# Rebalancing the end of a DLRM tower kernel: part of the second-to-last block's outer product moves to GpSimd, and the last full MLP group finishes earlier

A Trainium2 kernel in raw Bass, reviewed for correctness before it was run.

## The reference

~~~python
import numpy as np
import jax
import jax.numpy as jnp
def _softmax(x, axis=-1):
    return jax.nn.softmax(x, axis=axis)
def _gelu(x):
    return jax.nn.gelu(x, approximate=True)
def _silu(x):
    return jax.nn.silu(x)
def _sigmoid(x):
    return jax.nn.sigmoid(x)
def _layernorm(x, axis=-1, eps=1e-05):
    m = jnp.mean(x, axis=axis, keepdims=True)
    v = jnp.var(x, axis=axis, keepdims=True)
    return (x - m) / jnp.sqrt(v + eps)
def _scatter_add(tgt, idx, src, axis=0):
    return tgt.at[idx].add(src)
def _segment_sum(src, seg, n):
    return jax.ops.segment_sum(src, seg, n)
kernel_name = 'mk_dlrm_tower_d1_rec_r8_be876a'
def setup_inputs(seed: int=0):
    np.random.seed(seed)
    _w = jnp.asarray
    def _rec_inputs():
        import jax
        import jax.numpy as jnp
        _tk = jax.random.key(seed)
        dense_ctx = jax.random.normal(jax.random.fold_in(_tk, 190), (2048, 16), jnp.float32)
        ids = jnp.stack([jax.random.randint(jax.random.fold_in(_tk, 200 + f), (2048,), 0, v, jnp.int32) for f, v in enumerate([1000, 1250, 1000, 12500, 1000, 1250, 1250, 12500, 1000, 12500, 12500, 12500, 1250, 1250, 12500, 1250])], axis=1)
        tbl_0 = 0.05 * jax.random.normal(jax.random.fold_in(_tk, 500 + 0), (1000, 256), jnp.float32)
        tbl_1 = 0.05 * jax.random.normal(jax.random.fold_in(_tk, 500 + 1), (1250, 256), jnp.float32)
        tbl_2 = 0.05 * jax.random.normal(jax.random.fold_in(_tk, 500 + 2), (1000, 256), jnp.float32)
        tbl_3 = 0.05 * jax.random.normal(jax.random.fold_in(_tk, 500 + 3), (12500, 256), jnp.float32)
        tbl_4 = 0.05 * jax.random.normal(jax.random.fold_in(_tk, 500 + 4), (1000, 256), jnp.float32)
        tbl_5 = 0.05 * jax.random.normal(jax.random.fold_in(_tk, 500 + 5), (1250, 256), jnp.float32)
        tbl_6 = 0.05 * jax.random.normal(jax.random.fold_in(_tk, 500 + 6), (1250, 256), jnp.float32)
        tbl_7 = 0.05 * jax.random.normal(jax.random.fold_in(_tk, 500 + 7), (12500, 256), jnp.float32)
        tbl_8 = 0.05 * jax.random.normal(jax.random.fold_in(_tk, 500 + 8), (1000, 256), jnp.float32)
        tbl_9 = 0.05 * jax.random.normal(jax.random.fold_in(_tk, 500 + 9), (12500, 256), jnp.float32)
        tbl_10 = 0.05 * jax.random.normal(jax.random.fold_in(_tk, 500 + 10), (12500, 256), jnp.float32)
        tbl_11 = 0.05 * jax.random.normal(jax.random.fold_in(_tk, 500 + 11), (12500, 256), jnp.float32)
        tbl_12 = 0.05 * jax.random.normal(jax.random.fold_in(_tk, 500 + 12), (1250, 256), jnp.float32)
        tbl_13 = 0.05 * jax.random.normal(jax.random.fold_in(_tk, 500 + 13), (1250, 256), jnp.float32)
        tbl_14 = 0.05 * jax.random.normal(jax.random.fold_in(_tk, 500 + 14), (12500, 256), jnp.float32)
        tbl_15 = 0.05 * jax.random.normal(jax.random.fold_in(_tk, 500 + 15), (1250, 256), jnp.float32)
        _rk = jax.random.fold_in(_tk, 7)
        W_top1 = 0.125 * jax.random.normal(jax.random.fold_in(_tk, 801), (64, 512), jnp.float32)
        W_top2 = 0.0441942 * jax.random.normal(jax.random.fold_in(_tk, 802), (512, 256), jnp.float32)
        W_top3 = 0.0625 * jax.random.normal(jax.random.fold_in(_tk, 803), (256, 1), jnp.float32)
        b_top1 = jnp.zeros((512,), jnp.float32)
        b_top2 = jnp.zeros((256,), jnp.float32)
        return (dense_ctx, ids, tbl_0, tbl_1, tbl_2, tbl_3, tbl_4, tbl_5, tbl_6, tbl_7, tbl_8, tbl_9, tbl_10, tbl_11, tbl_12, tbl_13, tbl_14, tbl_15, W_top1, b_top1, W_top2, b_top2, W_top3)
    dense_ctx, ids, tbl_0, tbl_1, tbl_2, tbl_3, tbl_4, tbl_5, tbl_6, tbl_7, tbl_8, tbl_9, tbl_10, tbl_11, tbl_12, tbl_13, tbl_14, tbl_15, W_top1, b_top1, W_top2, b_top2, W_top3 = _rec_inputs()
    def _L0_rec_setup():
        import jax, jax.numpy as jnp
        import numpy as np
        B, F, E = (512, 16, 256)
        N_LAYERS = 3
        key = jax.random.key(seed)
        k1, k2, k3 = jax.random.split(key, 3)
        x = jax.random.normal(k1, (B, F, E), dtype=jnp.float32)
        Ws = jax.random.normal(k2, (N_LAYERS, F, F * F), dtype=jnp.float32) * 0.05
        bs = jax.random.normal(k3, (N_LAYERS, F), dtype=jnp.float32) * 0.05
        return {'x': x, 'Ws': Ws, 'bs': bs}
    _L0_rec_all = _L0_rec_setup()
    _L0_rec_in = {k: v for k, v in _L0_rec_all.items() if k in ('Ws', 'bs')}
    del _L0_rec_all
    return {'dense_ctx': dense_ctx, 'ids': ids, 'tbl_0': tbl_0, 'tbl_1': tbl_1, 'tbl_2': tbl_2, 'tbl_3': tbl_3, 'tbl_4': tbl_4, 'tbl_5': tbl_5, 'tbl_6': tbl_6, 'tbl_7': tbl_7, 'tbl_8': tbl_8, 'tbl_9': tbl_9, 'tbl_10': tbl_10, 'tbl_11': tbl_11, 'tbl_12': tbl_12, 'tbl_13': tbl_13, 'tbl_14': tbl_14, 'tbl_15': tbl_15, 'W_top1': W_top1, 'b_top1': b_top1, 'W_top2': W_top2, 'b_top2': b_top2, 'W_top3': W_top3, 'L0_rec_Ws': _L0_rec_in['Ws'], 'L0_rec_bs': _L0_rec_in['bs']}
def reference(dense_ctx, ids, tbl_0, tbl_1, tbl_2, tbl_3, tbl_4, tbl_5, tbl_6, tbl_7, tbl_8, tbl_9, tbl_10, tbl_11, tbl_12, tbl_13, tbl_14, tbl_15, W_top1, b_top1, W_top2, b_top2, W_top3, L0_rec_Ws, L0_rec_bs):
    import jax
    import jax.numpy as jnp
    def _L0_rec_ref(x, Ws, bs):
        import jax, jax.numpy as jnp
        import numpy as np
        B, F, E = (512, 16, 256)
        N_LAYERS = 3
        B_, F_, E_ = x.shape
        n_layers = Ws.shape[0]
        xk = x
        outs = []
        for i in range(n_layers):
            z = jnp.einsum('bfe,bge->bfge', x, xk).reshape(B_, F_ * F_, E_)
            z = jnp.swapaxes(z, 1, 2)
            z = jnp.einsum('bcl,oc->bol', z, Ws[i]) + bs[i][None, :, None]
            z = jax.nn.relu(z)
            z = jnp.sum(z, axis=-1)
            outs.append(z)
            xk = jnp.broadcast_to(z[:, :, None], (B_, F_, E_))
        return jnp.concatenate(outs, axis=1)
    e = jnp.stack([tbl_0[ids[:, 0]], tbl_1[ids[:, 1]], tbl_2[ids[:, 2]], tbl_3[ids[:, 3]], tbl_4[ids[:, 4]], tbl_5[ids[:, 5]], tbl_6[ids[:, 6]], tbl_7[ids[:, 7]], tbl_8[ids[:, 8]], tbl_9[ids[:, 9]], tbl_10[ids[:, 10]], tbl_11[ids[:, 11]], tbl_12[ids[:, 12]], tbl_13[ids[:, 13]], tbl_14[ids[:, 14]], tbl_15[ids[:, 15]]], axis=1)
    z = _L0_rec_ref(e, L0_rec_Ws, L0_rec_bs)
    z = z.reshape(z.shape[0], -1)
    h = jnp.concatenate([z, dense_ctx], axis=1)
    h = jnp.maximum(h @ W_top1 + b_top1, 0.0)
    h = jnp.maximum(h @ W_top2 + b_top2, 0.0)
    y = h @ W_top3
    return y
_drawn_inputs = setup_inputs
def setup_inputs(seed=0):
    import zlib
    import numpy as np
    out = dict(_drawn_inputs(seed))
    spreads = {'b_top1': (0.0, 2.0), 'b_top2': (0.0, 2.0)}
    factors = {'dense_ctx': 8.0}
    for name, (base, spread) in spreads.items():
        noise = np.random.default_rng([zlib.crc32(name.encode()), seed]).standard_normal(out[name].shape)
        drawn = base * np.exp(spread * noise) if base else spread * noise
        out[name] = jnp.asarray(drawn.astype(out[name].dtype))
    for name, factor in factors.items():
        out[name] = (out[name] * factor).astype(out[name].dtype)
    return out
~~~

## The kernel before

This version passed the check below.

Parts that the change does not touch are left out, as marked.

~~~python
from contextlib import ExitStack
import numpy as np
import concourse.bass as bass
from concourse import mybir
F32 = mybir.dt.float32
I32 = mybir.dt.int32
U32 = mybir.dt.uint32
ALU = mybir.AluOpType
ACT = mybir.ActivationFunctionType
P = 128
NF = 16
E = 256
HALVES = 2
NL = 3
NQ = 4
QF = NF // NQ
GROUPS = 4
GR = P // GROUPS
BANK = 512
BLOCK = QF * QF * P
UNITS = ((1, 0), (2, 0), (2, 1), (3, 0), (3, 1), (3, 2))
NU = len(UNITS)
PARTS = ("u0", "u1", "u2", "sq", "u3", "u4", "u5", "i0", "i1")
PAIRS = (("u0", "u1"), ("u2", "sq"), ("u3", "u4"), ("u5",), ("i0", "i1"))
LAST_PARTS = ("u0", "u1", "u2", "sq", "i0", "u3", "i1", "u4", "u5")
LAST_PAIRS = (("u0", "u1"), ("u2", "sq"), ("i0", "i1"), ("u3", "u4"), ("u5",))
NPARTS, NPAIRS = len(PARTS), len(PAIRS)
TILES = NQ * HALVES
TBANK = {(0, 0): 2, (0, 1): 2, (1, 0): 2, (1, 1): 0, (2, 0): 1, (2, 1): 2, (3, 0): 0, (3, 1): 1}
TFORMER = {(0, 0): (2, 1), (0, 1): (0, 0), (1, 0): (0, 1), (1, 1): (3, 0),
           (2, 0): (3, 1), (2, 1): (1, 0), (3, 0): (1, 1), (3, 1): (2, 0)}
FIRST_TBANK = TBANK | {(0, 0): 0, (0, 1): 1}
FIRST_TFORMER = {(1, 1): (0, 0), (2, 0): (0, 1), (2, 1): (1, 0), (3, 0): (1, 1), (3, 1): (2, 0)}
FIRST_READ = (1, 0)
WARM = {"first": 28, "second": 22, "end": 8}
PROD_RING = 3
INTRA = 6
VECTOR_INNER = (1, 6, 11)
PIECES = 2
OP = NF // PIECES
SLICES = {1: 5, 2: 6}
TURN = ("feat", "mlp_a", "mlp_b", "yt", "mlp_c")
LAST_TURN = ((0, "feat"), (0, "mlp_a"), (0, "yt"), (0, "mlp_b"), (1, "feat"), (0, "mlp_c"), (2, "feat"))
MLP_SLOTS = ("mlp_a", "mlp_b", "mlp_c")
MLP_GROUP = 4
MLP_STEPS = 7
TAIL_GROUPS = (3, 1)
LAST_OP = 4
TAIL_MOVERS = (("scalar",) * 6 + ("vector",),
               ("scalar", "vector", "scalar", "vector", "scalar", "vector", "scalar"))
VECTOR_SUMS = {(2, 2): 4, (1, 1): 10, (1, 2): 8}
def build(nc, tables, ids, w0t, w12t, bias0, bias12, dense, w1, b1, w2, b2, w3,
          identity, sel0, fold, y_out):
    NB = ids.shape[1] // NF
    H1, H2 = w1.shape[1], w2.shape[2]
    M1, M2 = H1 // P, H2 // P
    KH = w1.shape[0]
    ND = dense.shape[0]
    NT = NB // MLP_GROUP - 1
    LAST = NB - 1
    MC = MLP_GROUP * P
    with ExitStack() as ctx:
        def sb(name, shape, dt=F32):
            return ctx.enter_context(nc.sbuf_tensor(name, shape, dt))
        def ps(name, shape):
            return ctx.enter_context(nc.psum_tensor(name, shape, F32))
        def sem(name):
            return ctx.enter_context(nc.semaphore(name))
        x_rows = sb("x_rows", [P, 2, NF, E])
        xt = sb("xt", [P, 2, HALVES, NF, P])
        sq = sb("sq", [P, HALVES, NF * P])
        prod = sb("prod", [P, PROD_RING, HALVES, BLOCK])
        intra = sb("intra", [P, 2, HALVES, 2, INTRA * P])
        relu0 = sb("relu0", [P, 2, BANK])
        zs_sb = sb("zs_sb", [P, P])
        yt_sb = sb("yt_sb", [P, QF, P])
        z_all = sb("z_all", [P, 2, NL, NF])
        y_last = sb("y_last", [P, QF, GROUPS, 2, LAST_OP])
        outer = sb("outer", [P, PIECES, OP, NF * NF])
        feat = sb("feat", [KH, NB * P])
        h1 = sb("h1", [P, M1, MC])
        h2 = sb("h2", [P, M2, MC])
        y_row = sb("y_row", [1, MC])
        zeros = sb("zeros", [P, NF * NF])
        ids_sb = sb("ids_sb", [P, NB * NF], I32)
        w0_sb = sb("w0_sb", [P, HALVES, 2, GR])
        w12_sb = sb("w12_sb", [P, HALVES, GR])
        bias0_sb = sb("bias0_sb", [P, 1])
        bias12_sb = sb("bias12_sb", [P, 2, NF])
        ident = sb("ident", [P, P])
        sel0_sb = sb("sel0_sb", [P, 3, GR])
        fold_sb = sb("fold_sb", [P, NF])
        w1_sb = sb("w1_sb", [KH, H1])
        b1_sb = sb("b1_sb", [P, M1])
        w2_sb = sb("w2_sb", [P, M1, H2])
        b2_sb = sb("b2_sb", [P, M2])
        w3_sb = sb("w3_sb", [P, M2])
        t_ps = ps("t_ps", [P, 3, QF, P])
        z_ps = ps("z_ps", [P, 2, BANK])
        y_ps = ps("y_ps", [P, QF, GROUPS, 2, NF])
        turn_ps = ps("turn_ps", [P, BANK])
        zs_ps = ps("zs_ps", [P, BANK])
# ... lines 103 to 136 left out
        SETUP_LOADS = 6
        MLP_LOADS = 6
        GATHER = 16 * QF
# ... lines 140 to 142 left out
        def pairs_of(b):
            return LAST_PAIRS if b == LAST else PAIRS
        def part(b, name):
            return NPARTS * b + (LAST_PARTS if b == LAST else PARTS).index(name)
        def tbank(b, q, half):
            return (FIRST_TBANK if b == 0 else TBANK)[q, half]
        def copies(b, q, half):
            return tile(b, q, 1 - half if (b, q) == (0, FIRST_READ[0]) else half) + 1
        def weights_of(names):
            return 1 if "sq" in names else 3 - len(names) if len(names) == 1 else 0
        def pair_no(b, k):
            return NPAIRS * b + k
# ... lines 155 to 158 left out
        def unit_part(m):
            return part(m // NU, f"u{m % NU}")
        def vector_sums(b, layer):
            return VECTOR_SUMS.get((NB - b, layer), 0)
        def z_count(b, layer):
            n = 2 * NF * b + NF * layer
            return n - vector_count(b, layer)
        def vector_count(b, layer):
            return sum(n for (back, at), n in VECTOR_SUMS.items() if (NB - back, at) <= (b, layer))
        def slices(b, layer):
            return SLICES[layer] if b < LAST - 1 else 0
        def slice_count(b, layer):
            return sum(slices(back, at) for back in range(b + 1) for at in (1, 2) if (back, at) <= (b, layer))
        def op(b):
            return LAST_OP if b == LAST else OP
        def vector_channels(b):
            return NF - LAST_OP if b == LAST else NF
        def piece(b, layer, o):
            return 2 * PIECES * b + vector_channels(b) // op(b) * (layer - 1) + o // op(b)
        def mlp_slot(frame, kind):
            t, at = divmod(frame - MLP_GROUP - 1, MLP_GROUP)
            s = MLP_SLOTS.index(kind)
            if t < 0 or frame > LAST:
                return None
            if kind == "mlp_c":
                done = t if frame == LAST else t - 1
                return (done, M1 + M2, range(M2)) if done >= 0 and (at == 0 or frame == LAST) else None
            if at < 2:
                return t, 2 * at + s, range(1)
            if frame == LAST:
                return t, M1 + s, range(M1)
            return t, M1 + at - 2, range(M1 // 2 * s, M1 // 2 * (s + 1))
        def ends_step(frame, kind):
            at = mlp_slot(frame, kind)
            return at is not None and at[2].stop in (1, M2 if at[1] == M1 + M2 else M1)
        def has_turn(frame, kind):
            if kind == "feat":
                return 0 <= frame - 2 < NB
            if kind in MLP_SLOTS:
                return ends_step(frame, kind)
            return frame < NB
        def turn(frame, kind):
            order = [(f, k) for f in range(LAST) for k in TURN] + [(LAST + past, k) for past, k in LAST_TURN]
            return sum(has_turn(f, k) for f, k in order[:order.index((frame, kind))])
        def mlp_turn(t, i):
            for frame in range(NB):
                for kind in MLP_SLOTS:
                    if ends_step(frame, kind) and mlp_slot(frame, kind)[:2] == (t, i):
                        return turn(frame, kind)
        def tail_moves(g, i, engine):
            return sum(TAIL_MOVERS[at // MLP_STEPS][at % MLP_STEPS] == engine for at in range(MLP_STEPS * g + i))
        def wait_tail_moved(waiter, g, i):
            engine = TAIL_MOVERS[g][i]
            moved = {"scalar": tail_moved, "vector": vector_moved}[engine]
            waiter.wait_ge(moved, tail_moves(g, i + 1, engine))
        def outer_of(b):
            if b < LAST:
                return outer
            return prod[:, (NU * LAST + 2) % PROD_RING, :, :].rearrange("p k (i n) -> p k i n", n=NF * NF)
        def y_of(b):
            if b < LAST:
                return y_ps
            return t_ps[:, TBANK[2, 1], :, :].rearrange("p f (c l o) -> p f c l o", c=GROUPS, l=2)
        def tail_bank(g, i):
            lo, hi = tail_columns(g)
            n = hi - lo
            if i == M1 + M2:
                at = 0 if g == 0 else MC - n
                return y_ps[0:1, :, :, :, :].rearrange("p f c l o -> p (f c l o)")[:, at:at + n]
            if g == 0 and i == 2:
                return y_ps[:, :, :, :, :].rearrange("p f c l o -> p (f c l o)")[:, 0:n]
            if g == 0 and i < 2:
                return t_ps[:, i, :, :].rearrange("p f s -> p (f s)")[:, 0:n]
            if g == 0:
# ... lines 233 to 240 left out
        def _(sp):
# ... lines 242 to 251 left out
            sp.wait_ge(gathered[0][NQ - 1], GATHER)
            sp.dma_start(feat[KH - ND:KH, :], dense).then_inc(mlp_loaded, 16)
            sp.dma_start(w1_sb[:, :], w1).then_inc(mlp_loaded, 16)
            sp.dma_start(b1_sb[:, :], b1).then_inc(mlp_loaded, 16)
# ... lines 256 to 267 left out
        def _(pool):
            def gather(b, first, last):
# ... lines 270 to 272 left out
                for f in range(first, last):
                    if b >= 2 and (f == first or f % QF == 0):
                        pool.wait_ge(transposed, tile(b - 2, f // QF, 1) + 1)
                    pool.indirect_dma_start(
                        out=x_rows[:, par, f, :], out_offset=None, in_=tables[f],
                        in_offset=bass.IndirectOffsetOnAxis(ap=ids_sb[:, NF * b + f:NF * b + f + 1].bitcast(U32), axis=0),
                    ).then_inc(gathered[par][f // QF], 16)
            def inner_pairs(b, pair, apart):
                pool.wait_ge(copied, tile(b, 2 * pair + 1, 1) + 1)
                pool.wait_ge(contracted, part(b - 1, f"i{pair}") + 1)
                x = xt[:, b % 2, :, 2 * pair * QF:(2 * pair + 2) * QF, :].rearrange("p h (q i) s -> p h q (i s)", i=QF)
                q = 1 if pair == 0 and b in VECTOR_INNER else 0
                for d in apart:
                    at = sum(QF - nearer for nearer in range(1, d)) * P
                    n = (QF - d) * P
                    pool.tensor_tensor(intra[:, pair, :, q:, at:at + n], x[:, :, q:, 0:n],
                                       x[:, :, q:, d * P:d * P + n], ALU.mult).then_inc(intra_done, 1)
            def multiply_last_unit(half):
                q, r = UNITS[NU - 1]
                pool.wait_ge(copied, tile(LAST, q, half) + 1)
                pool.wait_ge(transposed, tile(LAST - 1, NQ - 1, 1) + 1)
                pool.tensor_tensor(
                    last_unit()[:, half, :].rearrange("p (f g s) -> p f g s", f=QF, g=QF),
                    xt[:, LAST % 2, half, q * QF:(q + 1) * QF, :].unsqueeze(2).to_broadcast([P, QF, QF, P]),
                    xt[:, LAST % 2, half, r * QF:(r + 1) * QF, :].unsqueeze(1).to_broadcast([P, QF, QF, P]),
                    ALU.mult).then_inc(pool_multiplied, 1)
            def outer_last(layer):
                if layer == 1:
                    pool.wait_ge(y_copied, 1)
                    pool.wait_ge(z0_moved, NB)
                else:
                    pool.wait_ge(z_ready, z_count(LAST, 1))
                    pool.wait_ge(vector_summed, vector_count(LAST, 1))
                o = NF - LAST_OP
                y = y_last[:, :, :, layer - 1, :].rearrange("p f c o -> p o (f c)")
                pool.tensor_tensor(
                    outer_of(LAST)[:, o // OP, o % OP:o % OP + LAST_OP, :].rearrange("p o (g f) -> p o g f", g=NF),
                    y.unsqueeze(2).to_broadcast([P, LAST_OP, NF, NF]),
                    z_all[:, LAST % 2, layer - 1, :].unsqueeze(1).unsqueeze(3).to_broadcast([P, LAST_OP, NF, NF]),
                    ALU.mult).then_inc(pool_outer, 1)
            pool.wait_ge(ids_first, 16)
            gather(0, 0, 2 * QF)
            gather(0, 2 * QF, 3 * QF)
            pool.wait_ge(transposed, tile(0, 1, 1) + 1)
            gather(0, 3 * QF, NF)
            pool.wait_ge(transposed, tile(0, 2, 1) + 1)
            pool.wait_ge(ids_loaded, 16)
            gather(1, 0, QF)
            pool.wait_ge(transposed, tile(0, 3, 0) + 1)
            gather(1, QF, 2 * QF)
            pool.wait_ge(transposed, tile(0, 3, 1) + 1)
            gather(1, 2 * QF, 3 * QF)
            pool.wait_ge(contracted, part(0, "u2") + 1)
            gather(1, 3 * QF, NF)
            pool.wait_ge(transposed, tile(1, 0, 1) + 1)
            gather(2, 0, QF)
            for b in range(1, LAST):
                inner_pairs(b, 0, (1,))
                gather(b + 1, 4, 7)
                inner_pairs(b, 0, (2,))
                gather(b + 1, 7, 10)
                inner_pairs(b, 0, (3,))
                gather(b + 1, 10, 12)
                inner_pairs(b, 1, (1,))
                gather(b + 1, 12, 15)
                inner_pairs(b, 1, (2,))
                gather(b + 1, 15, NF)
                gather(b + 2, 0, 2)
                inner_pairs(b, 1, (3,))
                gather(b + 2, 2, 4)
            inner_pairs(LAST, 0, (1, 2, 3))
            multiply_last_unit(0)
            inner_pairs(LAST, 1, (1, 2, 3))
            multiply_last_unit(1)
            outer_last(1)
            outer_last(2)
        @block.vector
        def _(dve):
            def multiply(b, u):
                q, r = UNITS[u]
                par = b % 2
                m = NU * b + u
                for half in range(HALVES):
                    if (b, q, half) == (0, *FIRST_READ):
                        dve.wait_ge(transposed, tile(b, q, half) + 1)
                    else:
                        dve.wait_ge(copied, copies(b, q, half))
                    if half == 0 and m >= PROD_RING:
                        dve.wait_ge(contracted, unit_part(m - PROD_RING) + 1)
                    dve.tensor_tensor(
                        prod[:, m % PROD_RING, half, :].rearrange("p (f g s) -> p f g s", f=QF, g=QF),
                        t_ps[:, tbank(b, q, half), :, :].unsqueeze(2).to_broadcast([P, QF, QF, P]),
                        xt[:, par, half, r * QF:(r + 1) * QF, :].unsqueeze(1).to_broadcast([P, QF, QF, P]),
                        ALU.mult).then_inc(multiplied, 1)
            def inner_pairs_first(q):
                dve.wait_ge(copied, tile(0, q, 1) + 1)
                x = xt[:, 0, :, q * QF:(q + 1) * QF, :].rearrange("p h i s -> p h (i s)")
                at = 0
                for d in (1, 2, 3):
                    n = (QF - d) * P
                    dve.tensor_tensor(intra[:, q // 2, :, q % 2, at:at + n], x[:, :, 0:n], x[:, :, d * P:d * P + n],
                                      ALU.mult).then_inc(intra_first, 1)
                    at += n
            def inner_pairs_shared(b):
                if b not in VECTOR_INNER:
                    return
                dve.wait_ge(copied, tile(b, 0, 1) + 1)
                dve.wait_ge(contracted, part(b - 1, "i0") + 1)
                x = xt[:, b % 2, :, 0:QF, :].rearrange("p h i s -> p h (i s)")
                at = 0
                for d in (1, 2, 3):
                    n = (QF - d) * P
                    dve.tensor_tensor(intra[:, 0, :, 0, at:at + n], x[:, :, 0:n], x[:, :, d * P:d * P + n],
                                      ALU.mult).then_inc(intra_shared, 1)
                    at += n
            def outer_piece(b, layer, o):
                if not 0 <= b < NB:
                    return
                n = op(b)
                m = NF - slices(b, layer)
                if m < NF:
                    dve.wait_ge(sliced, slice_count(b, layer))
                else:
                    if layer == 1:
                        dve.wait_ge(z0_moved, b + 1)
                        dve.wait_ge(y_turned, b + 1)
                        if b == LAST:
                            dve.wait_ge(y_copied, 1)
                    if (b, layer) != (LAST, 1):
                        dve.wait_ge(z_ready, z_count(b, layer - 1))
                        dve.wait_ge(vector_summed, vector_count(b, layer - 1))
                y = y_of(b)[:, :, :, layer - 1, o:o + n].rearrange("p f c o -> p o (f c)")
                dve.tensor_tensor(
                    outer_of(b)[:, o // OP, o % OP:o % OP + n, :].rearrange("p o (g f) -> p o g f", g=NF)[:, :, 0:m, :],
                    y.unsqueeze(2).to_broadcast([P, n, m, NF]),
                    z_all[:, b % 2, layer - 1, 0:m].unsqueeze(1).unsqueeze(3).to_broadcast([P, n, m, NF]),
                    ALU.mult).then_inc(outer_done, 1)
            def outer_pieces(b, layer):
                for o in range(0, vector_channels(b), op(b)):
                    outer_piece(b, layer, o)
            def vector_sum(b, layer, first, last):
                dve.wait_ge(zeroed, 1)
                for o in range(first, last):
                    if o < vector_channels(b):
                        dve.wait_ge(outer_done, piece(b, layer, o) + 1)
                    else:
                        dve.wait_ge(pool_outer, layer)
                    dve.scalar_tensor_tensor(
                        outer_of(b)[:, o // OP, o % OP, :], outer_of(b)[:, o // OP, o % OP, :],
                        bias12_sb[:, layer - 1, o:o + 1], zeros[:, :], ALU.add, ALU.max,
                        accum_out=z_all[:, b % 2, layer, o:o + 1]).then_inc(vector_summed, 1)
            def tail_vector_move(g, i):
                lo, hi = tail_columns(g)
                src = tail_bank(g, i)
                dve.wait_ge(tail_ready, MLP_STEPS * g + i + 1)
                if i == M1 + M2:
                    dve.wait_ge(stored, 16 * NT)
                    dve.tensor_copy(y_row[:, lo:hi], src).then_inc(vector_moved, 1)
                    return
                out, bias = (h1[:, i, lo:hi], b1_sb[:, i:i + 1]) if i < M1 else (h2[:, i - M1, lo:hi], b2_sb[:, i - M1:i - M1 + 1])
                dve.tensor_scalar(out, src, bias, 0.0, ALU.add, ALU.max).then_inc(vector_moved, 1)
            dve.memset(zeros[:, :], 0.0).then_inc(zeroed, 1)
            for frame in range(LAST):
                b = frame
# ... lines 437 to 470 left out
        def _(act):
            def copy_tile(b, q, half):
# ... lines 473 to 477 left out
                if (q, half) == (0, 0) and b >= 2:
                    act.wait_ge(multiplied, product(b - 1, 0, 0))
                    act.wait_ge(turn_ready, turn(b - 2, "yt") + 1)
                    if b == 2:
                        act.wait_ge(intra_first, 3 * NQ)
# ... lines 483 to 486 left out
                act.activation(xt[:, b % 2, half, q * QF:(q + 1) * QF, :], t_ps[:, tbank(b, q, half), :, :],
                               ACT.Copy).then_inc(copied, 1)
            def square(b, half):
                if half == 0:
# ... lines 491 to 505 left out
            def move_zs(b):
                if not 0 <= b < NB:
                    return
                act.wait_ge(summed, pair_no(b, NPAIRS - 1) + 1)
                act.activation(zs_sb[:, :], zs_ps[:, 0:P], ACT.Copy).then_inc(zs_moved, 1)
            def move_z0(b):
                if not 0 <= b < NB:
                    return
                act.wait_ge(folded, b + 1)
                act.activation(z_all[:, b % 2, 0, :], zs_ps[:, P:P + NF], ACT.Copy).then_inc(z0_moved, 1)
            def move_yt(b):
                if not b < NB:
                    return
                act.wait_ge(turn_ready, turn(b, "yt") + 1)
                act.activation(yt_sb[:, :, :].rearrange("p f s -> p (f s)"), turn_ps[:, :],
                               ACT.Copy).then_inc(turn_moved, 1)
            def slice_outer(b, layer):
                if b < 0 or slices(b, layer) == 0:
                    return
                if layer == 1:
                    act.wait_ge(z0_moved, b + 1)
                    act.wait_ge(y_turned, b + 1)
                if layer == 2 or b > 0:
                    act.wait_ge(z_ready, z_count(b, layer - 1))
                y = y_ps[:, :, :, layer - 1, :].rearrange("p f c o -> p o (f c)")
                out = outer[:, :, :, :].rearrange("p k i (g f) -> p (k i) g f", g=NF)
                for g in range(NF - slices(b, layer), NF):
                    act.activation(out[:, :, g, :], y, ACT.Copy,
                                   scale=z_all[:, b % 2, layer - 1, g:g + 1]).then_inc(sliced, 1)
            def sum_outer(b, layer, first, last):
                if not 0 <= b < NB:
                    return
                for o in range(first, min(last, NF - vector_sums(b, layer))):
                    if o == first or o % op(b) == 0:
                        act.wait_ge(outer_done, piece(b, layer, o) + 1)
                    act.activation(outer_of(b)[:, o // OP, o % OP, :], outer_of(b)[:, o // OP, o % OP, :], ACT.Relu,
                                   bias=bias12_sb[:, layer - 1, o:o + 1],
                                   accum_out=z_all[:, b % 2, layer, o:o + 1]).then_inc(z_ready, 1)
            def move_feat(b):
                if not 0 <= b < NB:
                    return
                act.wait_ge(turn_ready, turn(b + 2, "feat") + 1)
                act.activation(feat[0:NL * NF, b * P:(b + 1) * P], turn_ps[0:NL * NF, 0:P],
                               ACT.Copy).then_inc(turn_moved, 1)
            def copy_y_last():
                act.wait_ge(y_turned, NB)
                act.activation(y_last[:, :, :, :, :], y_of(LAST)[:, :, :, :, NF - LAST_OP:NF], ACT.Copy).then_inc(y_copied, 1)
            def mlp_move(t, i):
                act.wait_ge(turn_ready, mlp_turn(t, i) + 1)
                if t == 0 and i == 0:
                    act.wait_ge(mlp_loaded, 16 * MLP_LOADS)
                if i < M1:
                    act.activation(h1[:, i, :], turn_ps[:, :], ACT.Relu,
                                   bias=b1_sb[:, i:i + 1]).then_inc(turn_moved, 1)
                elif i < M1 + M2:
                    act.activation(h2[:, i - M1, :], turn_ps[:, :], ACT.Relu,
                                   bias=b2_sb[:, i - M1:i - M1 + 1]).then_inc(turn_moved, 1)
                else:
                    if t > 0:
                        act.wait_ge(stored, 16 * t)
                    act.activation(y_row[:, :], turn_ps[0:1, :], ACT.Copy).then_inc(turn_moved, 1)
            def tail_move(g, i):
                lo, hi = tail_columns(g)
                src = tail_bank(g, i)
                act.wait_ge(tail_ready, MLP_STEPS * g + i + 1)
                if i < M1:
                    act.activation(h1[:, i, lo:hi], src, ACT.Relu,
                                   bias=b1_sb[:, i:i + 1]).then_inc(tail_moved, 1)
                elif i < M1 + M2:
                    act.activation(h2[:, i - M1, lo:hi], src, ACT.Relu,
                                   bias=b2_sb[:, i - M1:i - M1 + 1]).then_inc(tail_moved, 1)
                else:
                    act.activation(y_row[:, lo:hi], src, ACT.Copy).then_inc(tail_moved, 1)
            def mlp_in(frame, kind):
                if ends_step(frame, kind):
                    mlp_move(*mlp_slot(frame, kind)[:2])
            for q, half in ((0, 0), (0, 1), (1, 1), (1, 0), (2, 0)):
                copy_tile(0, q, half)
            act.wait_ge(setup_loaded, 16 * SETUP_LOADS)
            for frame in range(LAST):
                b = frame
                sum_outer(b - 2, 2, OP // 2, OP)
                copy_tile(b, 2, 1)
                rectify(b - 1, 4)
                sum_outer(b - 2, 2, OP, OP + OP // 2)
                move_zs(b - 1)
                sum_outer(b - 2, 2, OP + OP // 2, NF)
                move_z0(b - 1)
                copy_tile(b, 3, 0)
# ... lines 595 to 599 left out
                square(b, 1)
                mlp_in(frame, "mlp_a")
                sum_outer(b - 1, 1, 0, OP // 2)
                copy_tile(b + 1, 0, 0)
                sum_outer(b - 1, 1, OP // 2, OP)
                mlp_in(frame, "mlp_b")
                sum_outer(b - 1, 1, OP, OP + OP // 2)
                sum_outer(b - 1, 1, OP + OP // 2, NF)
                copy_tile(b + 1, 0, 1)
                slice_outer(b - 1, 2)
# ... lines 610 to 613 left out
                move_yt(b)
                sum_outer(b - 1, 2, 0, OP // 2)
                rectify(b, 3)
                mlp_in(frame, "mlp_c")
                copy_tile(b + 1, 2, 0)
            sum_outer(LAST - 2, 2, 4, 8)
            copy_tile(LAST, 2, 1)
            sum_outer(LAST - 2, 2, 8, 12)
            rectify(LAST - 1, 4)
            sum_outer(LAST - 2, 2, 12, 16)
            copy_tile(LAST, 3, 0)
            move_zs(LAST - 1)
            move_feat(LAST - 2)
            rectify(LAST, 0)
            copy_tile(LAST, 3, 1)
            move_z0(LAST - 1)
            square(LAST, 0)
            square(LAST, 1)
            mlp_in(LAST, "mlp_a")
            sum_outer(LAST - 1, 1, 0, 4)
            move_yt(LAST)
            rectify(LAST, 1)
            sum_outer(LAST - 1, 1, 4, 8)
            sum_outer(LAST - 1, 1, 8, 12)
            copy_y_last()
            sum_outer(LAST - 1, 1, 12, 16)
            rectify(LAST, 2)
            rectify(LAST, 3)
            sum_outer(LAST - 1, 2, 0, 2)
            rectify(LAST, 4)
            sum_outer(LAST - 1, 2, 2, 3)
            move_zs(LAST)
            sum_outer(LAST - 1, 2, 3, 4)
            move_z0(LAST)
            sum_outer(LAST - 1, 2, 4, 8)
            sum_outer(LAST - 1, 2, 8, 12)
            mlp_in(LAST, "mlp_b")
            move_feat(LAST - 1)
            sum_outer(LAST, 1, 0, 2)
            sum_outer(LAST, 1, 2, 4)
            sum_outer(LAST, 1, 4, 6)
            tail_move(0, 0)
            tail_move(0, 1)
            tail_move(0, 2)
            tail_move(0, 3)
            mlp_in(LAST, "mlp_c")
            sum_outer(LAST, 2, 0, 2)
            sum_outer(LAST, 2, 2, 4)
            tail_move(0, 4)
            tail_move(0, 5)
            sum_outer(LAST, 2, 4, 6)
            sum_outer(LAST, 2, 6, 8)
            move_feat(LAST)
            tail_move(1, 0)
            tail_move(1, 2)
            tail_move(1, 4)
            tail_move(1, 6)
        @block.tensor
        def _(pe):
            def transpose_tile(b, q, half):
                if not b < NB:
                    return
                par = b % 2
                if half == 0:
                    pe.wait_ge(gathered[par][q], GATHER * (b // 2 + 1))
                fq, fhalf = FIRST_TFORMER.get((q, half), (NQ, 0)) if b == 0 else TFORMER[q, half]
                fb = b if (fq, fhalf) < (q, half) else b - 1
                if fb >= 0:
                    pe.wait_ge(copied, copies(fb, fq, fhalf))
# ... lines 683 to 688 left out
            def contract(b, name):
# ... lines 690 to 694 left out
                m = pair_no(b, k)
                if slot == 0 and m >= 2:
                    pe.wait_ge(rectified, m - 1)
                if name[0] == "i":
                    pair = int(name[1])
                    if b == 0:
                        pe.wait_ge(intra_first, 3 * 2 * (pair + 1))
                    else:
                        pe.wait_ge(intra_done, INTRA * (b - 1) + 3 * (pair + 1))
                    if pair == 0 and b in VECTOR_INNER:
                        pe.wait_ge(intra_shared, 3 * (VECTOR_INNER.index(b) + 1))
                    src = intra[:, pair, :, :, :].rearrange("p h q n -> p h (q n)")
# ... lines 707 to 744 left out
            def form_yt(b):
                if not b < NB:
                    return
                pe.wait_ge(turn_moved, turn(b, "yt"))
                pe.wait_ge(copied, tile(b, 3, 1) + 1)
                for half in range(HALVES):
# ... lines 751 to 755 left out
            def turn_y(b):
                if not 0 <= b < NB:
                    return
                pe.wait_ge(turn_moved, turn(b, "yt") + 1)
                if b == LAST:
                    pe.wait_ge(copied, tile(LAST, 2, 1) + 1)
# ... lines 762 to 764 left out
                for f in range(QF):
                    mm = pe.transpose(y_of(b)[:, f, :, :, :].rearrange("p c l o -> p (c l o)"), yt_sb[:, f, :],
                                      ident[:, :])
                mm.then_inc(y_turned, 1)
            def form_feat(b):
                if not 0 <= b < NB:
                    return
                pe.wait_ge(turn_moved, turn(b + 2, "feat"))
                pe.wait_ge(z_ready, z_count(b, 2))
                if vector_sums(b, 2) > 0:
                    pe.wait_ge(vector_summed, vector_count(b, 2))
# ... lines 776 to 795 left out
            def tail_h1(g, i):
                lo, hi = tail_columns(g)
                if i == 0:
                    pe.wait_ge(turn_moved, turn(LAST + 1 + g, "feat") + 1)
                if g == 0 and i == 0:
                    pe.wait_ge(multiplied, product(LAST, NU - 1, 0))
# ... lines 802 to 819 left out
            def tail_y(g):
# ... lines 821 to 825 left out
                mm.then_inc(tail_ready, 1)
            def mlp_in(frame, kind):
                at = mlp_slot(frame, kind)
                if at is not None:
# ... lines 830 to 843 left out
            for frame in range(LAST):
# ... lines 845 to 869 left out
                contract(b, "i0")
                mlp_in(frame, "mlp_c")
                transpose_tile(b + 1, 2, 0)
                sum_pairs(b, 2)
# ... lines 874 to 883 left out
            transpose_tile(LAST, 3, 1)
            mlp_in(LAST, "mlp_a")
            contract(LAST, "u2")
            form_yt(LAST)
# ... lines 888 to 891 left out
            sum_pairs(LAST, 1)
            contract(LAST, "u3")
            contract(LAST, "i1")
            contract(LAST, "u4")
            sum_pairs(LAST, 2)
            contract(LAST, "u5")
            sum_pairs(LAST, 3)
            sum_pairs(LAST, 4)
            fold_z0(LAST)
            mlp_in(LAST, "mlp_b")
            form_feat(LAST - 1)
            tail_h1(0, 0)
            tail_h1(0, 1)
            tail_h1(0, 2)
            tail_h1(0, 3)
            mlp_in(LAST, "mlp_c")
            tail_h2(0, 0)
            tail_h2(0, 1)
            tail_h2(0, 2)
            tail_h2(0, 3)
            tail_y(0)
            pe.wait_ge(turn_moved, turn(LAST + 2, "feat"))
            keep_warm("end")
            form_feat(LAST)
            tail_h1(1, 0)
            tail_h1(1, 1)
            tail_h1(1, 2)
            tail_h1(1, 3)
            tail_h2(1, 0)
            tail_h2(1, 1)
            tail_h2(1, 2)
            tail_h2(1, 3)
            tail_y(1)
def kernel(**inputs):
# ... lines 926 to 933 left out
    w0t = np.zeros((P, HALVES, 2, 2, NF), np.float32)
    bias0 = np.zeros((GROUPS, 2, NF), np.float32)
    bias0[:] = bs[0]
    bias12 = np.zeros((P, 2, NF), np.float32)
    bias12[:] = bs[1:]
    sel0 = np.zeros((GROUPS, 2, NF, 3, GR), np.float32)
    fold = np.zeros((GROUPS, 2, NF, NF), np.float32)
    for u in range(2):
        w0t[:, :, u, u, :] = ws[0].T.reshape(HALVES, P, NF).transpose(1, 0, 2)
# ... lines 943 to 966 left out
    args = [nc.dram_tensor(f"in_{k}", v.shape, mybir.dt.from_np(v.dtype), kind="ExternalInput").ap()
            for k, v in arrays.items()]
    out = nc.dram_tensor("out_y", (1, n), F32, kind="ExternalOutput").ap()
# ... lines 970 to 973 left out
~~~

## The change

The change shortens the drain after the last sample block. GpSimd now forms channels 12 to 15 of block `LAST - 1`'s second-layer outer product, from a small SBUF copy `y_former` that ScalarE makes of `y_ps`, so VectorE multiplies only twelve channels there. The third MLP group starts its second layer in frame `LAST - 1`, in the free `mlp_c` slot. Its output step then fits in `mlp_b` of the last frame, and the `mlp_c` turn at the very end goes away.

~~~diff
--- before.py
+++ after.py
@@ -39,9 +39,9 @@
 PIECES = 2
 OP = NF // PIECES
 SLICES = {1: 5, 2: 6}
 TURN = ("feat", "mlp_a", "mlp_b", "yt", "mlp_c")
-LAST_TURN = ((0, "feat"), (0, "mlp_a"), (0, "yt"), (0, "mlp_b"), (1, "feat"), (0, "mlp_c"), (2, "feat"))
+LAST_TURN = ((0, "feat"), (0, "mlp_a"), (0, "yt"), (0, "mlp_b"), (1, "feat"), (2, "feat"))
 MLP_SLOTS = ("mlp_a", "mlp_b", "mlp_c")
 MLP_GROUP = 4
 MLP_STEPS = 7
 TAIL_GROUPS = (3, 1)
@@ -74,8 +74,9 @@
         relu0 = sb("relu0", [P, 2, BANK])
         zs_sb = sb("zs_sb", [P, P])
         yt_sb = sb("yt_sb", [P, QF, P])
         z_all = sb("z_all", [P, 2, NL, NF])
+        y_former = sb("y_former", [P, QF, GROUPS, LAST_OP])
         y_last = sb("y_last", [P, QF, GROUPS, 2, LAST_OP])
         outer = sb("outer", [P, PIECES, OP, NF * NF])
         feat = sb("feat", [KH, NB * P])
         h1 = sb("h1", [P, M1, MC])
@@ -170,24 +171,24 @@
         def slice_count(b, layer):
             return sum(slices(back, at) for back in range(b + 1) for at in (1, 2) if (back, at) <= (b, layer))
         def op(b):
             return LAST_OP if b == LAST else OP
-        def vector_channels(b):
-            return NF - LAST_OP if b == LAST else NF
+        def vector_channels(b, layer):
+            return NF - LAST_OP if (b, layer) > (LAST - 1, 1) else NF
         def piece(b, layer, o):
-            return 2 * PIECES * b + vector_channels(b) // op(b) * (layer - 1) + o // op(b)
+            return 2 * PIECES * b + vector_channels(b, 1) // op(b) * (layer - 1) + o // op(b)
         def mlp_slot(frame, kind):
             t, at = divmod(frame - MLP_GROUP - 1, MLP_GROUP)
             s = MLP_SLOTS.index(kind)
+            if frame == LAST or (frame, kind) == (LAST - 1, "mlp_c"):
+                i = M1 + (frame - LAST + 1) * (1 + s)
+                return (t, i, range(M2 if i == M1 + M2 else M1)) if i <= M1 + M2 else None
             if t < 0 or frame > LAST:
                 return None
             if kind == "mlp_c":
-                done = t if frame == LAST else t - 1
-                return (done, M1 + M2, range(M2)) if done >= 0 and (at == 0 or frame == LAST) else None
+                return (t - 1, M1 + M2, range(M2)) if t > 0 and at == 0 else None
             if at < 2:
                 return t, 2 * at + s, range(1)
-            if frame == LAST:
-                return t, M1 + s, range(M1)
             return t, M1 + at - 2, range(M1 // 2 * s, M1 // 2 * (s + 1))
         def ends_step(frame, kind):
             at = mlp_slot(frame, kind)
             return at is not None and at[2].stop in (1, M2 if at[1] == M1 + M2 else M1)
@@ -295,11 +296,21 @@
                     last_unit()[:, half, :].rearrange("p (f g s) -> p f g s", f=QF, g=QF),
                     xt[:, LAST % 2, half, q * QF:(q + 1) * QF, :].unsqueeze(2).to_broadcast([P, QF, QF, P]),
                     xt[:, LAST % 2, half, r * QF:(r + 1) * QF, :].unsqueeze(1).to_broadcast([P, QF, QF, P]),
                     ALU.mult).then_inc(pool_multiplied, 1)
+            def outer_former():
+                pool.wait_ge(y_copied, 1)
+                pool.wait_ge(z_ready, z_count(LAST - 1, 1))
+                o = NF - LAST_OP
+                y = y_former[:, :, :, :].rearrange("p f c o -> p o (f c)")
+                pool.tensor_tensor(
+                    outer[:, o // OP, o % OP:o % OP + LAST_OP, :].rearrange("p o (g f) -> p o g f", g=NF),
+                    y.unsqueeze(2).to_broadcast([P, LAST_OP, NF, NF]),
+                    z_all[:, (LAST - 1) % 2, 1, :].unsqueeze(1).unsqueeze(3).to_broadcast([P, LAST_OP, NF, NF]),
+                    ALU.mult).then_inc(pool_outer, 1)
             def outer_last(layer):
                 if layer == 1:
-                    pool.wait_ge(y_copied, 1)
+                    pool.wait_ge(y_copied, 2)
                     pool.wait_ge(z0_moved, NB)
                 else:
                     pool.wait_ge(z_ready, z_count(LAST, 1))
                     pool.wait_ge(vector_summed, vector_count(LAST, 1))
@@ -343,8 +354,9 @@
             inner_pairs(LAST, 0, (1, 2, 3))
             multiply_last_unit(0)
             inner_pairs(LAST, 1, (1, 2, 3))
             multiply_last_unit(1)
+            outer_former()
             outer_last(1)
             outer_last(2)
         @block.vector
         def _(dve):
@@ -387,18 +399,18 @@
                     at += n
             def outer_piece(b, layer, o):
                 if not 0 <= b < NB:
                     return
-                n = op(b)
+                n = min(op(b), vector_channels(b, layer) - o)
                 m = NF - slices(b, layer)
                 if m < NF:
                     dve.wait_ge(sliced, slice_count(b, layer))
                 else:
                     if layer == 1:
                         dve.wait_ge(z0_moved, b + 1)
                         dve.wait_ge(y_turned, b + 1)
                         if b == LAST:
-                            dve.wait_ge(y_copied, 1)
+                            dve.wait_ge(y_copied, 2)
                     if (b, layer) != (LAST, 1):
                         dve.wait_ge(z_ready, z_count(b, layer - 1))
                         dve.wait_ge(vector_summed, vector_count(b, layer - 1))
                 y = y_of(b)[:, :, :, layer - 1, o:o + n].rearrange("p f c o -> p o (f c)")
@@ -407,17 +419,17 @@
                     y.unsqueeze(2).to_broadcast([P, n, m, NF]),
                     z_all[:, b % 2, layer - 1, 0:m].unsqueeze(1).unsqueeze(3).to_broadcast([P, n, m, NF]),
                     ALU.mult).then_inc(outer_done, 1)
             def outer_pieces(b, layer):
-                for o in range(0, vector_channels(b), op(b)):
+                for o in range(0, vector_channels(b, layer), op(b)):
                     outer_piece(b, layer, o)
             def vector_sum(b, layer, first, last):
                 dve.wait_ge(zeroed, 1)
                 for o in range(first, last):
-                    if o < vector_channels(b):
+                    if o < vector_channels(b, layer):
                         dve.wait_ge(outer_done, piece(b, layer, o) + 1)
                     else:
-                        dve.wait_ge(pool_outer, layer)
+                        dve.wait_ge(pool_outer, 1 if b < LAST else 1 + layer)
                     dve.scalar_tensor_tensor(
                         outer_of(b)[:, o // OP, o % OP, :], outer_of(b)[:, o // OP, o % OP, :],
                         bias12_sb[:, layer - 1, o:o + 1], zeros[:, :], ALU.add, ALU.max,
                         accum_out=z_all[:, b % 2, layer, o:o + 1]).then_inc(vector_summed, 1)
@@ -546,8 +558,11 @@
                     return
                 act.wait_ge(turn_ready, turn(b + 2, "feat") + 1)
                 act.activation(feat[0:NL * NF, b * P:(b + 1) * P], turn_ps[0:NL * NF, 0:P],
                                ACT.Copy).then_inc(turn_moved, 1)
+            def copy_y_former():
+                act.wait_ge(y_turned, LAST)
+                act.activation(y_former[:, :, :, :], y_ps[:, :, :, 1, NF - LAST_OP:NF], ACT.Copy).then_inc(y_copied, 1)
             def copy_y_last():
                 act.wait_ge(y_turned, NB)
                 act.activation(y_last[:, :, :, :, :], y_of(LAST)[:, :, :, :, NF - LAST_OP:NF], ACT.Copy).then_inc(y_copied, 1)
             def mlp_move(t, i):
@@ -628,8 +643,9 @@
             copy_tile(LAST, 3, 1)
             move_z0(LAST - 1)
             square(LAST, 0)
             square(LAST, 1)
+            copy_y_former()
             mlp_in(LAST, "mlp_a")
             sum_outer(LAST - 1, 1, 0, 4)
             move_yt(LAST)
             rectify(LAST, 1)
@@ -645,25 +661,22 @@
             move_zs(LAST)
             sum_outer(LAST - 1, 2, 3, 4)
             move_z0(LAST)
             sum_outer(LAST - 1, 2, 4, 8)
+            mlp_in(LAST, "mlp_b")
             sum_outer(LAST - 1, 2, 8, 12)
-            mlp_in(LAST, "mlp_b")
             move_feat(LAST - 1)
             sum_outer(LAST, 1, 0, 2)
             sum_outer(LAST, 1, 2, 4)
             sum_outer(LAST, 1, 4, 6)
             tail_move(0, 0)
             tail_move(0, 1)
             tail_move(0, 2)
             tail_move(0, 3)
-            mlp_in(LAST, "mlp_c")
-            sum_outer(LAST, 2, 0, 2)
-            sum_outer(LAST, 2, 2, 4)
+            sum_outer(LAST, 2, 0, 4)
+            sum_outer(LAST, 2, 4, 8)
             tail_move(0, 4)
             tail_move(0, 5)
-            sum_outer(LAST, 2, 4, 6)
-            sum_outer(LAST, 2, 6, 8)
             move_feat(LAST)
             tail_move(1, 0)
             tail_move(1, 2)
             tail_move(1, 4)
@@ -903,9 +916,8 @@
             tail_h1(0, 0)
             tail_h1(0, 1)
             tail_h1(0, 2)
             tail_h1(0, 3)
-            mlp_in(LAST, "mlp_c")
             tail_h2(0, 0)
             tail_h2(0, 1)
             tail_h2(0, 2)
             tail_h2(0, 3)
~~~

## The check

The check is the build for the chip, then a run in the instruction-level simulator with its race detector on. The run must end, and the outputs must be finite and agree with the reference within bounds. The ways it can end:

A. it passes
B. a data race: two accesses to the same memory (SBUF, PSUM or DRAM) that nothing orders, a PSUM bank conflict among them
C. a semaphore race: a wait that different increments can meet, or an increment or clear that is not ordered with a wait and can change what the wait sees
D. deadlock or hang: instructions wait on each other for ever, whether the build finds the cycle, the simulator stops, or the run times out
E. NaN or inf turns up in an output or on the way
F. wrong values: finite, but they differ from the reference by more than the check allows
G. a read of memory that was never written or still holds another tile's data, or an access out of bounds
H. the build refuses the kernel: no space, an operand or instruction that the hardware rules do not allow, or a check of the builder such as low-precision accumulation
I. the chip stops the program with an error

## The review, before the run

Sizes: NB = 16, LAST = 15, NT = 3, M1 = 4, M2 = 2.

**MLP schedule.** Frame 14 `mlp_c` gives t = 2 and i = 4 with `range(4)`. Frame 15 gives i = 5 for `mlp_a`, i = 6 with `range(2)` for `mlp_b`, and None for `mlp_c`. Steps 0 to 3 of t = 2 still fall in frames 13 and 14. `ends_step` accepts all three new slots. `mlp_turn` short-circuits on the None, so it never looks up the removed `(15, "mlp_c")`. Step 4 comes after `yt` in `TURN`, and the loops of PE and ScalarE already call `mlp_in(frame, "mlp_c")` there. h1, h2 and `y_row` are reused only after their PE readers or the `stored` waits. Safe.

**Counts.**
- `vector_channels(14, 2)` is 12, so `outer_piece(14, 2, 8)` has n = 4.
- There are still two pieces, and `piece(14, 2, 8) + 1` = 60 matches the 60 increments made by then. Block 15 starts at 60.
- `pool_outer` reaches 1, 2 and 3, against waits of 1 (block 14) and `1 + layer` (block 15).
- `y_copied` reaches 1 and 2, both from ScalarE in program order. The visible waits for `copy_y_last` became 2.

**`outer`, channels 12 to 15.** GpSimd waits for `z_count(14, 1)` = 464. That is after ScalarE has summed all sixteen layer-1 channels in place. VectorE's new piece covers `outer[:, 1, 0:4]` and GpSimd's covers `[:, 1, 4:8]`, so they are disjoint. `z_all[:, 0, 1, :]` is complete by then. The `y_former` strides merge to sixteen (f c) entries. Safe.

**Space.** `y_former` adds 256 bytes per partition. The listed tensors come to about 212,450 bytes of the about 208 KiB that the Trainium skill's SBUF page leaves on trn2. Tight, but it fits.

**Deadlock.** `turn_y(14)` must precede `form_yt(LAST)`, because `yt_sb` is reused. The new `act.wait_ge(y_turned, LAST)` should therefore be met without ScalarE's later work. VectorE's last-frame order is not shown. Moving `sum_outer(LAST, 2, 4, 8)` ahead of `tail_move(0, 4)` needs the layer-2 pieces to precede the tail move on VectorE, which is the natural order.

**`y_ps`: the least trustworthy place.** Block 14's y occupies one full bank (4·4·2·16 = 512 fp32). Two engines now read it after `turn_y(14)`:
- ScalarE in `copy_y_former`, which waits only for `y_turned` ≥ 15.
- VectorE in `outer_piece(14, 1, o)`. Since `slices(14, 1)` is 0, it waits for `z0_moved` ≥ 15, `y_turned` ≥ 15 and `z_count(14, 0)` = 448.

On ScalarE, `move_z0(LAST - 1)` precedes `square(LAST, 0)`, `square(LAST, 1)` and `copy_y_former()`. So `z0_moved` releases VectorE before the copy. ScalarE first waits for those pieces in `sum_outer(LAST - 1, 1, 0, 4)`, after the copy. The only new VectorE wait is under `if b == LAST`, as far as `outer_piece` goes. No visible semaphore puts the copy before or after the layer-1 pieces.

Time does not separate them reliably either. Two squares of 2048 elements take about 3.8 µs and two pieces about 4.6 µs, so the copy can fall inside the second piece.

The accesses are both reads. The Trainium skill's PSUM page says ScalarE and VectorE in one bank and quadrant at once collide, reads against reads included, even at different columns.

The earlier code avoids exactly this everywhere:
- `multiply` waits for `copied` on the very tile it reads from `t_ps`, except for the `FIRST_READ` tile, whose copy waits for `multiplied` instead.
- Blocks with slices wait for `sliced`.
- Block 15 waits for `y_copied` although it only reads beside the copy.

Block 14 had no ScalarE reader of `y_ps` before, and it gets no such wait now. The hidden VectorE body could close this by waiting on ScalarE's copy or later ScalarE work, or on PE work after `form_yt(LAST)`. `multiply(LAST, 3)` and `multiply(LAST, 4)` wait only for u0 and u1 and for ScalarE's copies of the tiles they read, which all come earlier.

**Tail use of `y_ps`.** `tail_h1(0, 2)` overwrites it only after `feat` of block 14, hence after all of these reads. Safe.

**Numerics.** The same products are formed on another engine in fp32. Safe.

Chances: A 0.30, B 0.59, C 0.02, D 0.03, E 0.005, F 0.015, G 0.01, H 0.025, I 0.005.

Forecast: B

## The result

The version failed with a data race.

~~~text
PsumBankConflict: PSUM bank conflict (core 0): DVE READ(y_ps) and the earlier Activation READ(y_ps) both use PSUM bank 5, partitions 0-31, and nothing orders them: the earlier instruction is Activation instruction #917 and engine DVE is only synchronized with Activation instructions through #914. Two engines may not access one 2048-byte PSUM bank within the same 32-partition quadrant at the same time, reads included and whether or not their bytes overlap (here partitions 0-127 on Activation and 0-127 on DVE): the bank is one single-ported RAM per partition and the hardware does not arbitrate. On trn2 the NEFF runs to completion and NRT reports TRAINIUM_NC_ERROR_TYPE_PSUM_COLLISION (NRT_EXEC_COMPLETED_WITH_ERR, code 1004), a colliding read can return corrupted data and a colliding Activation or DVE write is mostly dropped; measured for every pairing of a PE write, an Activation read or write and a DVE read or write in one block, clean across quadrants and across banks. Order the two with a semaphore wait, or put them on different banks. (neuron-cc's scheduler fences such pairs, in a pass concourse does not run; Tile serializes the accesses to each PSUM bank.)
Prior Instruction I-3479 : ACT Activation wait:S[y_turned]>=15 out=[dt.float32@y_former_set:[[64, 128], [1, 64]]] in=[dt.float32@y_ps_set+28:[[512, 128], [32, 16], [1, 4]], 0, 1, 0] func=ActivationFunctionType.Copy  update:S[y_copied]++1
Current Instruction I-1858 : DVE TensorTensor wait:S[vector_summed]>=0 out=[dt.float32@outer_set:[[4096, 128], [1, 2048]]] in=[dt.float32@y_ps_set:[[512, 128], [1, 8], [0, 16], [32, 16]], dt.float32@z_all_set:[[96, 128], [0, 8], [1, 16], [0, 16]]] op=AluOpType.mult  update:S[outer_done]++1
~~~

## The repair

A later version passed the same check. Against the failing version:

~~~diff
--- before.py
+++ after.py
@@ -402,20 +402,20 @@
                     return
                 n = min(op(b), vector_channels(b, layer) - o)
                 m = NF - slices(b, layer)
                 if m < NF:
                     dve.wait_ge(sliced, slice_count(b, layer))
                 else:
                     if layer == 1:
                         dve.wait_ge(z0_moved, b + 1)
                         dve.wait_ge(y_turned, b + 1)
-                        if b == LAST:
-                            dve.wait_ge(y_copied, 2)
+                        if b >= LAST - 1:
+                            dve.wait_ge(y_copied, b - LAST + 2)
                     if (b, layer) != (LAST, 1):
                         dve.wait_ge(z_ready, z_count(b, layer - 1))
                         dve.wait_ge(vector_summed, vector_count(b, layer - 1))
                 y = y_of(b)[:, :, :, layer - 1, o:o + n].rearrange("p f c o -> p o (f c)")
                 dve.tensor_tensor(
                     outer_of(b)[:, o // OP, o % OP:o % OP + n, :].rearrange("p o (g f) -> p o g f", g=NF)[:, :, 0:m, :],
                     y.unsqueeze(2).to_broadcast([P, n, m, NF]),
                     z_all[:, b % 2, layer - 1, 0:m].unsqueeze(1).unsqueeze(3).to_broadcast([P, n, m, NF]),
                     ALU.mult).then_inc(outer_done, 1)
@@ -635,22 +635,22 @@
             copy_tile(LAST, 2, 1)
             sum_outer(LAST - 2, 2, 8, 12)
             rectify(LAST - 1, 4)
             sum_outer(LAST - 2, 2, 12, 16)
             copy_tile(LAST, 3, 0)
             move_zs(LAST - 1)
             move_feat(LAST - 2)
             rectify(LAST, 0)
             copy_tile(LAST, 3, 1)
+            copy_y_former()
             move_z0(LAST - 1)
             square(LAST, 0)
             square(LAST, 1)
-            copy_y_former()
             mlp_in(LAST, "mlp_a")
             sum_outer(LAST - 1, 1, 0, 4)
             move_yt(LAST)
             rectify(LAST, 1)
             sum_outer(LAST - 1, 1, 4, 8)
             sum_outer(LAST - 1, 1, 8, 12)
             copy_y_last()
             sum_outer(LAST - 1, 1, 12, 16)
             rectify(LAST, 2)
~~~

## Which parts matter

Each of these was run through the same check:

- only the part of the repair at lines 411 to 412 (from `if b == LAST:`) of the failing version: passed the check
- only the part of the repair at lines 644 to 644 (from `move_z0(LAST - 1)`) of the failing version: failed with a data race ("RaceCondition: Single-core race (core 0) / WRITE(y_former) without proper synchronization with prior op WRITE(y_former) which is Activation instruction #914, but this WRITE is only synchronized with Activation instructions through #913. / Prior Instruction I-3473 : ACT Activation wait:S[y_turned]>=15 out=[dt.float32@y_former_set:[[64, 128], [1, 64]]] in=[dt.float32@y_ps_set+28:[[512, 128], [32, 16], [1, 4]], 0, 1, 0] func=ActivationFunctionType.Copy  update:S[y_copied]++1")
- only the part of the repair at lines 647 to 647 (from `copy_y_former()`) of the failing version: read memory that it had not written, or went out of bounds ("RuntimeError: Attempt to read data for sbuf tensor y_former (id: 15) accessed memory that's uninitialized")

## Why

**Fault.** The change added a second engine that reads block 14's `y_ps`, and did not order it against the first. The new reader is `copy_y_former` on ScalarE:

`act.activation(y_former[:, :, :, :], y_ps[:, :, :, 1, NF - LAST_OP:NF], ACT.Copy).then_inc(y_copied, 1)`

The old reader is `outer_piece` on VectorE. Its only wait on `y_copied` stood under `if b == LAST:`, so block 14's layer-1 pieces did not wait for the copy.

**The two instructions.** The Activation reads `y_ps_set+28`. Layer index 1 times 16 channels plus 12 is 28, so this is `copy_y_former`.

The VectorE instruction reads `y_ps` at offset 0 and writes 2048 elements of `outer` at offset 0, which is eight channels from o = 0. Its `z_all` offset is 0, so the block is even and the layer is 1. All sixteen rows are taken, so `slices` is 0 and b is at least LAST - 1. That makes it `outer_piece(14, 1, 0)`. The printed `vector_summed>=0` agrees, since `vector_count(14, 0)` is 0.

**What orders them.** That piece waits for `z0_moved` ≥ 15, `y_turned` ≥ 15, `z_ready` ≥ 448 and `vector_summed` ≥ 0. The copy waits for `y_turned` ≥ 15 too, so that wait is met for both by the same `turn_y(14)`. The latest ScalarE work in VectorE's waits is `move_z0(LAST - 1)`.

ScalarE's code order is `move_z0(LAST - 1)`, `square(LAST, 0)`, `square(LAST, 1)`, `copy_y_former()`. The tool calls the copy #917 and says VectorE is synchronized through #914. In the partial run, a copy inserted just ahead of `move_z0` is itself #914, which fits `move_z0` being #914 in the failing version.

The copy reads channels 12 to 15 of layer 2 and the piece reads layer 1, so their bytes do not overlap. They share bank 5 on the same quadrants, and that is what the tool objects to.

**Repair.** The cure is the new wait:

`if b >= LAST - 1:` with `dve.wait_ge(y_copied, b - LAST + 2)`

For block 14 the value is 1, which only `copy_y_former` supplies first. For block 15 it is still 2. The increment sits on the copy itself, so VectorE starts that piece only after the read has finished. This part alone passed. The copy needs nothing from VectorE's later pieces, and that run ended.

**The move of `copy_y_former()`** ahead of `move_z0(LAST - 1)` is not needed for the check. Its likely use is to release the new wait earlier; nothing shown times it.

Its two halves, run singly, break in other ways. The insertion alone leaves two copies, and the second write of `y_former` is unordered with the first. The deletion alone leaves no copy: `copy_y_last` then meets GpSimd's `y_copied` ≥ 1, and `outer_former` reads an unwritten `y_former`.

**Not settled.** Both halves of the move without the new wait were not run. That order would put the copy before the `z0_moved` increment, and might suffice. How long the two reads would overlap is not shown either.

## On a chip

The hazard is real on a chip whenever the two reads overlap in time: the Trainium skill's PSUM page reports that ScalarE and VectorE reads of one bank and quadrant collide, end the run with status 1004 and mostly return wrong data. Here that could corrupt block 14's layer-1 products or the `y_former` copy. Whether they would overlap in a given run is not shown.

## The review in hindsight

The review forecast B and named the pair of instructions the tool reported. The deciding step was to list block 14's readers of `y_ps` and then look for a semaphore between them: "So `z0_moved` releases VectorE before the copy", together with "The only new VectorE wait is under `if b == LAST`". It also did not dismiss the pair because both are reads at different columns.

One weak point is the timing estimate, "the copy can fall inside the second piece". It supposed that VectorE begins as soon as `z0_moved` releases it, although VectorE's order in the last frame is left out. The report names the first piece, with the copy as the earlier access. The forecast did not need the estimate, because the missing order decides it.

The chance of 0.30 left for a pass reflected the hidden VectorE body. The suspicions it closed, on counts, space, `pool_outer` and the MLP slots, agree with the run of the wait alone, which passed with all of those lines in place.

## What to carry to other kernels

When a change gives a PSUM tile a reader on another engine, list every engine that touches that bank and find the semaphore between each pair, reads against reads included and whatever columns they use. Two readers that wait for the same producer are not ordered with each other by that wait. When a guard such as `if b == LAST:` exists for one block, and the change makes another block behave like it, check whether the guard must cover that block too, and with which count.
